# A change to a kernel

A Trainium2 kernel in raw Bass for eight cores. Each change is traced through the code before it is run; then its result is given, and at the end why.

## The inputs

From the reference program:

~~~python
kernel_name = 'mk_decoder_postln_d2_seqx_r8_97d042'
~~~

The reference program's inputs, by name, type and shape, before any split over the cores:

~~~text
x: float32 [32, 100, 256]
ctx_512: float32 [32, 1444, 64]
L0_attn_Wq: float32 [256, 256]
L0_attn_bq: float32 [256]
L0_attn_Wk: float32 [256, 256]
L0_attn_bk: float32 [256]
L0_attn_Wv: float32 [256, 256]
L0_attn_bv: float32 [256]
L0_attn_Wo: float32 [256, 256]
L0_attn_bo: float32 [256]
L0_xattn_Wq: float32 [256, 256]
L0_xattn_Wkv_expand: float32 [512, 64]
L0_xattn_Wout: float32 [256, 256]
L0_ffn_W1: float32 [1024, 256]
L0_ffn_W2: float32 [256, 1024]
L1_attn_w_norm: float32 [256]
L1_attn_w_qkv: float32 [384, 256]
L1_attn_w_out: float32 [256, 256]
L1_xattn_Wq: float32 [2048, 256]
L1_xattn_w_kc_q: float32 [16, 128, 192]
L1_xattn_w_kc_kv: float32 [16, 128, 64]
L1_xattn_W_qr: float32 [16, 192, 64]
L1_xattn_W_kr: float32 [16, 64, 64]
L1_xattn_Wo: float32 [256, 2048]
L1_ffn_w_gate: float32 [1024, 256]
L1_ffn_w_up: float32 [1024, 256]
L1_ffn_w_down: float32 [256, 1024]
~~~

## The kernel

This version passes the check below. Parts that the changes do not touch are left out, as marked.

~~~python
from contextlib import ExitStack
import numpy as np
import concourse.bass as bass
from concourse import mybir
F32 = mybir.dt.float32
F16 = mybir.dt.float16
BF16 = mybir.dt.bfloat16
ALU = mybir.AluOpType
ACT = mybir.ActivationFunctionType
AX = mybir.AxisListType
P = 128
CORES = 8
BY_BATCH = ("x", "ctx_512")
SLOTS = 4
HALF = SLOTS // 2
D = 256
DC = D // P
FF = 1024
FC = FF // P
LAT = 64
H0, HD0 = 16, 16
H1, KV1, HD1 = 32, 8, 8
HX, KX, QX, RX = 16, 128, 192, 64
QH = QX // 2
NKEY = 1444
NCH = 12
# ... lines 27 to 34 left out
HPB = 4
VROWS = P // HPB
SUM_ROW = HD0
NPIECE = 3
WSCALE = 64.0
UH = 4
UNITS = HX // UH
PAIRS = NCH // 2
CPIECE = NCH // NPIECE
# ... lines 44 to 56 left out
    return next(g for g, group in enumerate(GROUPS) if stage in group)
# ... lines 58 to 64 left out
        for stage in GROUPS[g]:
# ... lines 66 to 77 left out
def shape_constants(T):
# ... lines 79 to 92 left out
    cos1 = np.tile(np.concatenate([c, c], 1), (1, H1 + KV1)).astype(np.float32)
    sin1 = np.tile(np.concatenate([-s, s], 1), (1, H1 + KV1)).astype(np.float32)
# ... lines 95 to 102 left out
def decoder_kernel(nc, a):
    B, T, _ = a["x"].shape
    assert B == SLOTS and T <= P and HPB * T <= 512
    UQ = UH * T
    HU = UQ // 2
    with ExitStack() as ctx:
        def sb(name, shape, dt=F32):
            return ctx.enter_context(nc.sbuf_tensor(name, shape, dt))
        sems = {}
        def sem(name):
            if name not in sems:
                sems[name] = ctx.enter_context(nc.semaphore(name))
            return sems[name]
        ident = sb("ident_sb", [P, P])
        ident_b = sb("ident_b", [P, P], BF16)
        ident_h = sb("ident_h", [P, P], F16)
        ident_m = sb("ident_m", [P, P], F16)
        ones = sb("ones", [P, P])
        mhalf = sb("mhalf", [P, 1])
        eps = sb("eps", [P, 1])
        per_d = sb("per_d", [P, 1])
        minus = sb("minus", [P, 1])
        causal = sb("causal_sb", [T, T])
        mask = sb("mask", [T, HPB, T], BF16)
        rows0 = sb("rows0_sb", [P, P // HD0])
        rows1 = sb("rows1_sb", [P, P // PART1])
        picks0 = sb("picks0_sb", [P, HPB, HD0 + 1])
        picks1 = sb("picks1_sb", [P, HPB, HD1 + 1])
        cos1 = sb("cos1_sb", [T, (H1 + KV1) * HD1])
        sin1 = sb("sin1_sb", [T, (H1 + KV1) * HD1])
# ... lines 133 to 135 left out
        w_a0 = {k: w_a0_all[:, n] for n, k in enumerate(("Wq", "Wk", "Wv", "Wo"))}
# ... lines 137 to 141 left out
        w_f0a = sb("f0_W1", [P, DC, FF])
        w_f0b = sb("f0_W2", [P, FC, D])
        w_norm = sb("w_norm_sb", [T, D])
        NQKV = (H1 + 2 * KV1) * HD1
        w_qkv_i = sb("w_qkv_i", [P, DC, NQKV], BF16)
        w_out_i = sb("w_out_i", [P, DC, D], BF16)
        w_f1g, w_f1d = w_f0a, w_f0b
        w_f1u = w_a0_all[:].rearrange("p n c e -> p (n c e)").rearrange("p (c f) -> p c f", c=DC)
# ... lines 150 to 169 left out
        score_room = sb("scores", [P, SLOTS, HPB * T])
        scores = [score_room[0:T, j].rearrange("t (h k) -> t h k", h=HPB) for j in range(SLOTS)]
# ... lines 172 to 187 left out
        w_f1s = [[parts_room[:, (2 * n + low) * DC:(2 * n + low + 1) * DC, :] for low in range(2)] for n in range(2)]
# ... lines 189 to 199 left out
        keyT_hi = [b.bitcast(F16)[:, 0:NKEY] for b in hid_room]
        q_hl = [sb(f"q_hl{i}", [P, UQ], F16) for i in range(2)]
        q_hm = [sb(f"q_hm{i}", [LAT + 1, UQ], F16) for i in range(2)]
        q_odd = [sb(f"q_odd{i}", [P, HU], F16) for i in range(2)]
        pmax = sb("pmax", [T, UH, NPIECE])
# ... lines 205 to 228 left out
        wq_h, kckv_h, woT_h = [[w[:, lo:hi] for w in w128_h]
                               for lo, hi in ((0, D), (D, D + LAT), (D + LAT, D + LAT + D))]
# ... lines 231 to 243 left out
        def group_keys(j):
            return rot[j][:, H1 * HD1:].rearrange("t (g d) -> t g d", g=KV1).unsqueeze(2)\
                .broadcast_to([T, KV1, H1 // KV1, HD1])
# ... lines 247 to 250 left out
                    (w_out, a["L1_attn_w_out"].rearrange("(c p) e -> p c e", p=P))]
        x0_loads = [(w_x0kv, a["L0_xattn_Wkv_expand"]),
                    (w_x0q, a["L0_xattn_Wq"].rearrange("(c p) e -> p c e", p=P)),
                    (w_x0o, a["L0_xattn_Wout"].rearrange("(c p) e -> p c e", p=P))]
        f0_loads = [(w_f0a, a["L0_ffn_W1"].rearrange("(c p) e -> p c e", p=P)),
                    (w_f0b, a["L0_ffn_W2"].rearrange("(c p) e -> p c e", p=P))]
        rotary_loads = [(cosx, a["cosx"]), (sinx, a["sinx"]), (cos1, a["cos1"]), (sin1, a["sin1"]),
                        (w_norm, a["L1_attn_w_norm"].to_broadcast([T, D]))]
        late_loads = [(w_f1g[:], a["L1_ffn_w_gate"].rearrange("(c p) e -> p c e", p=P)),
                      (w_f1u, a["L1_ffn_w_up"].rearrange("(c p) e -> p c e", p=P)),
                      (w_f1d[:], a["L1_ffn_w_down"].rearrange("(c p) e -> p c e", p=P))]
        ROTATE_AT = [FRONT[FRONT.index(first) + n] for first in (("x0", H0 // HPB - 1, "turn"), ("a1", 0, "turn"))
                     for n in range(4)]
        ROTATE_STEPS = range(6, 30, 3)
        ROUND_AT = "hid_b"
        PREP_FROM = "ln3"
        PREP_TO = "out_a1"
        PREP_SLOTS = (1, 3)
        prep_points = [(stage, j) for stage, j in front_order() if j in PREP_SLOTS
# ... lines 270 to 275 stand in the diff
            eng.wait_ge(sem(name), j * R + r + 1)
        step_count = {"vector_step": 0, "pool_step": 0}
        def after_step(eng, name):
            step_count[name] += 1
            eng.wait_ge(sem(name), step_count[name])
        def need_round(eng, name, j, r, R):
            eng.wait_ge(half_sem(name, j), r * HALF + j % HALF + 1)
        FILL = {"x0_pause": 1, "oT1": 1, "ln3": 1, "normed": 2, "quant_x": 3, "quant_xT": 1, "qkv1": 1, "rope": 2, "low1": 3,
                "qT1": 1, "kT1": 1, "kT1_pause": 4, ("a1", 0, "scores"): 2, ("a1", 0, "turn"): 2, ("a1", 1, "scores"): 2,
                "quant_o": 3, "out_a1": 2}
        FILL_TURN, FILL_QUERY, FILL_MAX, FILL_ROW, FILL_CHUNK = 4, 4, 2, 4, 4
        EARLY_KEYS = {(("a1", 2 * n, "values"), SLOTS - 1): n for n in range(NPIECE)}
# ... lines 288 to 292 left out
        def need_nth(eng, name, j, tag, tags):
            if tags is XNORMS:
                eng.wait_ge(sem(name), norm_order.index((tag, j, 0)) + 1)
            else:
                eng.wait_ge(half_sem(name, j), tags.index(tag) * HALF + j % HALF + 1)
        def norm_sem(name, j):
            return sem(name) if name.startswith("xnorm") else half_sem(name, j)
        NU = SLOTS * UNITS
        NPAIR = NU * PAIRS
        SUM_OPS = PAIRS
        def added(g):
            U, p = divmod(g, PAIRS)
# ... lines 305 to 311 stand in the diff
        FFN = [("gate", 0), ("up", 0), ("gate", 1), ("up", 1)]
        def between(U, p):
# ... lines 314 to 320 stand in the diff
                uses.append([(FFN[p - 2][0], j - 1, FFN[p - 2][1])])
            if u == 2 and 0 < j < SLOTS - 1 and p == 1:
                uses.append([("down", j - 1, 0)])
            if u == UNITS - 2 and p in KEYS_AT and j < SLOTS - 1:
                uses.append([("keys", j + 1, KEYS_AT.index(p))])
            if p == 0 and u == UNITS - 2 and j + 1 < SLOTS:
                uses.append([("turn", j + 1, 0)])
            return uses
        def unit_items(g):
            U, p = divmod(g, PAIRS)
# ... lines 331 to 364 stand in the diff
            ends = [("front_end", j, 0) for j in range(SLOTS)]
            return ends[:1] + [("turn", 0, 0)] + late + [("query", 0, 0)] + ends[1:] \
                + maxima_of(0, 0, MAXIMA) + [("row", 0, 0), ("query", 1, 0)] \
                + [("chunk", 0, 0), ("chunk", 1, 0)]
# ... lines 369 to 374 left out
        ITEMS = opening() + [x for g in range(NPAIR) for x in unit_items(g)] + tail()
        norm_order = [item for item in ITEMS if item[0] in XNORMS]
        USES = ("keys", "query", "max", "row", "sums", "out", "flip", "gate", "up", "down", "turn")
        numbers = {x: n for n, x in enumerate(x for x in ITEMS if x[0] in USES and x[:2] != ("turn", 0))}
        BY_ACT = ("row",)
        act_count = {x: n + 1 for n, x in enumerate(x for x in numbers if x[0] in BY_ACT)}
        dve_count = {x: n + 1 for n, x in enumerate(x for x in numbers if x[0] not in BY_ACT)}
        def released(eng, item):
            if item in act_count:
                eng.wait_ge(sem("act_read"), act_count[item])
            else:
                eng.wait_ge(sem("dve_read"), dve_count[item])
        switch = ITEMS.index(("front_end", SLOTS - 1, 0))
        before, last_in, bank_of, first_use = {}, {}, {}, {}
        held = None
        FIRST_QUERY = ("query", 0, 0)
        before[FIRST_QUERY], first_use[FIRST_QUERY], bank_of[FIRST_QUERY] = [], [], SCORE[:1]
        for at, item in enumerate(ITEMS):
            if item == FIRST_QUERY:
                continue
            if item in numbers and item not in bank_of or item[0] == "out_begin":
# ... lines 396 to 409 left out
        def _(sp):
            sp.dma_start(xf_room[:], a["x"].rearrange("b t d -> t b d")).then_inc(sem("x_in"), 16)
            sp.dma_start(ctx_head[:], a["ctx_512"][:, 0:T, :].rearrange("b t d -> t b d")).then_inc(sem("x_in"), 16)
            sp.dma_start(ident[:], a["ident"]).then_inc(sem("x_in"), 16)
            def load(pairs, name):
                for dst, src in pairs:
                    sp.dma_start(dst[:], src).then_inc(sem(name), 16)
# ... lines 417 to 420 left out
            def load_head(h):
                i = h % 2
                if h >= 2:
                    sp.wait_ge(sem("head_weights_used"), h - 1)
                for dst, src in ((w128_h[i], a["head_w128"][h]), (w96_h[i], a["head_w96"][h]), (w64_h[i], a["head_w64"][h])):
                    sp.dma_start(dst, src).then_inc(sem(f"head_weights{i}"), 16)
# ... lines 427 to 430 left out
            sp.wait_ge(sem("tables_set"), 1)
            full = (KP - 1) * NCH
            for j in range(SLOTS):
                sp.dma_start(ctx_tok[j][0:KP - 1, :, :], a["ctx_512"][j, 0:full, :].rearrange("(p c) d -> p c d", c=NCH))\
                    .then_inc(sem("ctx_in"), 16)
                sp.dma_start(ctx_tok[j][KP - 1:KP, 0:LASTK, :], a["ctx_512"][j, full:NKEY, :]
                             .rearrange("(p c) d -> p c d", c=LASTK)).then_inc(sem("ctx_in"), 16)
            for h in range(2, HX):
                load_head(h)
            for j in (HALF - 1, SLOTS - 1):
                need(sp, "out_f0", j)
            for dst, src in late_loads:
                sp.dma_start(dst, src).then_inc(sem("late_weights"), 16)
            def repeat_keys(j):
                for k in range(NPIECE):
                    sp.wait_ge(sem("key_again"), j * NPIECE + k + 1)
                    lo, hi = chunk_at(k * CPIECE), chunk_at((k + 1) * CPIECE)
                    sp.dma_start(keyT_hi[j][LAT:P, lo:hi], keyT_hi[j][0:LAT, lo:hi]).then_inc(sem("key_twice"), 16)
            sp.wait_ge(sem("key_ones"), 1)
            for j in range(1, SLOTS):
                need_round(sp, "a1_scores", j, H1 // HPB - 1, H1 // HPB)
                sp.dma_start(keyT_lo[j][LAT:LAT + 1, :], keyT_lo[0][LAT:LAT + 1, :]).then_inc(sem("ones_again"), 16)
            repeat_keys(1)
            for j in range(SLOTS):
                if j + 2 < SLOTS:
                    repeat_keys(j + 2)
                need(sp, "final", j)
                sp.dma_start(a["out"][j], y[j][:]).then_inc(sem("stored"), 16)
            sp.wait_ge(sem("stored"), 16 * B)
        @block.tensor
        def _(pe):
            def mm(out, lhsT, rhs, start=True, stop=True):
                return nc.tensor.matmul(out, lhsT, rhs, start=start, stop=stop)
# ... lines 464 to 466 left out
            def fill(n):
                for _ in range(2 * n):
                    mm(psum[:, ACC, 0:2 * P], ident_b[:], filler)
# ... lines 470 to 513 left out
            def attention_round(j, stage):
                tag, r, half = stage
                heads, groups, hd, picks = (H0, H0, HD0, picks0) if tag == "x0" else (H1, KV1, HD1, picks1)
# ... lines 517 to 550 left out
            def front(j, stage):
# ... lines 552 to 565 left out
                elif stage == "kv_x0":
# ... lines 567 to 570 left out
                    mm(bank[0:T, DC * T:DC * T + D], ctx_headT[j][:], w_x0kv[:, D:2 * D]).then_inc(sem("kv_x0"), 1)
# ... lines 572 to 594 left out
                elif stage in ("hid_a", "hid_b"):
                    second = stage == "hid_b"
# ... lines 597 to 601 left out
                    feature_major(bank, w_f0a, xT[j], range(second * HPB, (second + 1) * HPB)).then_inc(half_sem("hid0", j), 1)
                elif stage == "out_f0":
                    need(pe, "gelu", j)
                    project(bank[0:T, 0:D], hid[j], w_f0b, FC).then_inc(sem("out_f0"), 1)
# ... lines 606 to 626 left out
            def project_heads(out, j, first, end):
                pe.wait_ge(sem("unit_out"), j * UNITS + end * UNITS // (HX // 2))
# ... lines 629 to 648 left out
            def score_chunk(n):
                U, c = divmod(n, NCH)
                j = U // UNITS
                if c == 0:
# ... lines 653 to 656 left out
                    pe.wait_ge(sem("q_again"), U + 1)
# ... lines 658 to 663 left out
                mm(out, keyT_lo[j][:, at:at + K], q_hm[U % 2][:], False, True).then_inc(sem("chunk_scores"), 1)
            def value_pair(g):
                U, p = divmod(g, PAIRS)
                pe.wait_ge(sem("chunk_exp"), (2 * g + 2))
                if p == 0 and U >= 1:
                    pe.wait_ge(sem("context_copied"), U)
# ... lines 670 to 676 left out
            def walk(items):
                for item in items:
# ... lines 679 to 690 left out
                    elif what == "out_begin":
# ... lines 692 to 706 left out
                    elif what == "query":
                        j, u = divmod(i, UNITS)
                        if u < 2 and j == 0:
                            need(pe, "xT4_sb", j)
                        elif u < 2:
                            released(pe, ("turn", j, 0))
                        for pair in range(UH // 2):
                            h = u * UH + 2 * pair
                            last = split_product(out[:, pair * T:(pair + 1) * T],
                                                 [[score_w[:, low, c, h:h + 2, :].rearrange("p h l -> p (h l)")
                                                   for c in range(DC)] for low in range(2)], xTx[j])
                        last.then_inc(sem("work_ready"), 1)
                        if i == 0:
                            fill(FILL_QUERY)
# ... lines 721 to 734 stand in the diff
                    elif what == "row":
                        pe.wait_ge(sem("umax"), (i + 1))
                        for h in range(UH):
                            last = mm(out[LAT:LAT + 1, h * T:(h + 1) * T], umax[:, h:h + 1], ident_m[0:T, 0:T])
                        last.then_inc(sem("work_ready"), 1)
                    elif what == "sums":
# ... lines 741 to 743 left out
                        else:
                            pe.wait_ge(sem("prob_sum"), i * SUM_OPS + PAIRS - 2)
                            pe.wait_ge(sem("chunk_exp"), 2 * NPAIR)
                            parts = [psums[:, 0], psums[:, 1], prob[(NPAIR - 1) % 4][:, 0], prob[(NPAIR - 1) % 4][:, 1]]
                        for n, part_of in enumerate(parts):
                            K = KP if n < 2 else chunk_keys(NCH - 1)
                            for half in range(2):
                                last = mm(out[half * LAT:(half + 1) * LAT, 0:HU], ones[0:K, 0:LAT],
                                          part_of[0:K, half * HU:(half + 1) * HU], n == 0, n == len(parts) - 1)
# ... lines 753 to 758 left out
                    elif what in ("gate", "up"):
                        released(pe, ("flip", i, 0))
                        pe.wait_ge(sem("w_split"), SPLITS)
                        for n in range(HPB):
                            m = k * HPB + n
                            last = split_product(out[:, n * T:(n + 1) * T],
                                                 [[w[:, c, m * P:(m + 1) * P] for c in range(DC)] for w in w_f1s[what == "up"]],
                                                 xTf)
                        last.then_inc(sem("work_ready"), 1)
                    elif what == "down":
                        pe.wait_ge(sem("late_weights"), 16 * len(late_loads))
# ... lines 770 to 775 left out
            for stage, j in front_order():
                if (stage, j) == (ROUND_AT, 0):
                    pe.wait_ge(sem("wabs"), 1)
                    mm(psum[:, 3, 0:2], ones[:], wstat[:, 0:2]).then_inc(sem("wabs_sum"), 1)
# ... lines 780 to 788 left out
        def _(act):
            def run(out, in_, func=ACT.Copy, **kw):
                return nc.scalar.activation(out, in_, func, **kw)
            def measure_weights():
                act.wait_ge(sem("a1_weights"), 16 * len(a1_loads))
                run(wtmp, w_qkv[:], ACT.Abs, accum_out=wstat[:, 0:1]).then_inc(sem("wabs_qkv"), 1)
                act.wait_ge(sem("wabs_qkv"), 1)
                run(wtmp[:, :, 0:D], w_out[:], ACT.Abs, accum_out=wstat[:, 1:2]).then_inc(sem("wabs"), 1)
            def prepare_head(n):
# ... lines 798 to 800 left out
                if third == 0:
                    act.wait_ge(sem("qrkr"), h + 1)
                    run(qrkr[i].rearrange("p c d -> p (c d)"), psum[0:QH, 1, 0:2 * LAT]).then_inc(sem("qrkr_sb"), 1)
                elif third == 1:
                    act.wait_ge(sem("cqk"), h + 1)
                    run(cqk[i], psum[:, 1, 2 * LAT:3 * LAT]).then_inc(sem("cqk_sb"), 1)
# ... lines 807 to 815 left out
            def front(j, stage):
                bank = front_bank[j]
                if isinstance(stage, tuple):
                    tag, r, half = stage
                    R, hd = (H0 // HPB, HD0) if tag == "x0" else (H1 // HPB, HD1)
                    if half == "values":
                        need_round(act, tag + "_values", j, r, R)
                        run(outT[j], bank[:, PVC:PVC + T]).then_inc(half_sem(tag + "_outT", j), 1)
                    elif half != "scores":
                        need_round(act, tag + "_turned", j, r, R + 1)
                        if half == "turn":
                            run(probsT[j][:], bank[0:T, 0:HPB * T].rearrange("p (h t) -> p h t", h=HPB), ACT.Exp,
                                scale=hd ** -0.5).then_inc(half_sem(tag + "_exp", j), 1)
# ... lines 829 to 833 left out
                elif stage in ("xT0", "xT1", "oT1", "xT2"):
# ... lines 835 to 837 left out
                    run(xT[j][:], two(bank)).then_inc(sem(stage + "_sb"), 1)
                elif stage == "qk0":
                    need(act, "qk0", j)
                    for n, bias in enumerate((0, 1)):
                        for c in range(DC):
                            z = bank[:, (n * DC + c) * T:(n * DC + c + 1) * T]
                            run(expq[j][:, n, c, :], z, ACT.Exp, bias=b_a0[:, bias, c:c + 1])
                            last = run(reluq[j][:, n, c, :], z, ACT.Relu, bias=b_a0[:, bias, c:c + 1])
                    last.then_inc(sem("exp_relu"), 1)
                elif stage == "kv_x0":
                    need(act, "kv_x0", j)
                    act.wait_ge(sem("tables_set"), 1)
                    run(kT0[j][:], two(bank)).then_inc(sem("kT0"), 1)
                    run(vaug[j][:, :, 0:HD0], bank[0:T, DC * T:DC * T + D].rearrange("p (h d) -> p h d", h=H0))\
                        .then_inc(sem("x0_v"), 1)
                elif stage == "q_x0":
                    need(act, "q_x0", j)
                    run(qT[j][:], two(bank)).then_inc(sem("x0_qT"), 1)
                elif stage == "hid_b":
                    if j % 2 == 1:
                        for i in (j - 1, j):
                            need(act, "grid", i)
                            run(hid[i][:], hid[i][:], ACT.Gelu_apprx_tanh).then_inc(sem("gelu"), 1)
                elif stage == "normed":
                    need(act, "ln3", j)
                    run(normed[j][:], xf[j][:], ACT.Square, accum_out=stat[j][:, 10:11]).then_inc(sem("squares"), 1)
                elif stage in ("quant_xT", "quant_oT"):
                    need(act, stage, j)
                    run(quantT[j][:], two(bank.bitcast(BF16))).then_inc(sem(stage + "_sb"), 1)
                elif stage == "rope":
                    need(act, "rotated", j)
                    q = rot[j][:, 0:H1 * HD1].rearrange("t (h d) -> t h d", d=HD1)
                    for s in (0, 2):
                        run(qparts[j][:, :, s, :], q)
                    for s in (0, 1):
                        last = run(kparts[j][:, :, s, :].rearrange("t (g r) d -> t g r d", g=KV1), group_keys(j))
                    last.then_inc(sem("high1"), 1)
                elif stage == "qT1":
# ... lines 876 to 881 stand in the diff
                    run(keyT_hi[j][0:LAT, lo:hi], w[0:LAT, 0:hi - lo]).then_inc(sem("key_again"), 1)
                    return
                run(keyT_hi[j][0:LAT, lo:hi], w[0:LAT, 0:hi - lo])
                run(keyT_hi[j][LAT:P, lo:hi], w[0:LAT, 0:hi - lo]).then_inc(sem("key_again"), 1)
# ... lines 886 to 889 left out
            def exp_chunk(n):
# ... lines 891 to 896 left out
                run(prob[g % 4][0:K, s, :], psum[0:K, SCORE[n % len(SCORE)], 0:UQ], ACT.Exp).then_inc(sem("chunk_exp"), 1)
            def walk(items):
                for item in items:
# ... lines 900 to 904 left out
                    elif what == "context":
                        act.wait_ge(sem("pairs_used"), (i + 1) * PAIRS)
                        u = i % UNITS
                        run(ctxn[u // 2][:, u % 2 * HU:(u % 2 + 1) * HU], psum[:, ACC, 0:HU]).then_inc(sem("context_copied"), 1)
                    elif what in ("ln5_end", "final_end"):
# ... lines 910 to 920 stand in the diff
                    elif what in ("turn", "keys", "query", "flip", "gate", "row"):
                        act.wait_ge(sem("work_ready"), numbers[item] + 1)
                        w = work_bank(item)
                        if what == "turn":
                            run(xTx[i][:, :, 0:T], two(w)).then_inc(sem("x_high"), 1)
                        elif what == "row":
                            run(q_hm[i % 2][LAT:LAT + 1, :], w[LAT:LAT + 1, 0:UQ]).then_inc(sem("act_read"), 1)
                        elif what == "keys":
                            copy_keys(i, k, w)
                        elif what == "query":
                            even, odd = w[0:LAT, 0:HU], w[LAT:P, 0:HU]
                            run(q_hl[i % 2][0:LAT, 0:HU], even, scale=1.0 / WSCALE)
                            run(q_odd[i % 2][LAT:P, :], odd, scale=1.0 / WSCALE)
                            run(q_hl[i % 2][0:LAT, HU:UQ], odd, scale=1.0 / WSCALE).then_inc(sem("q_high"), 1)
                        elif what == "flip":
                            run(xTf[:, :, 0:T], two(w)).then_inc(sem("f_high"), 1)
                        else:
                            run(fhid[:, k, :], w[:, 0:HPB * T], ACT.Tanh, scale=0.5 / WSCALE).then_inc(sem("tanh"), 1)
            for stage, j in front_order():
                if (stage, j) == (ROUND_AT, 0):
                    measure_weights()
                front(j, stage)
                if (stage, j) in PREPARE:
# ... lines 944 to 949 stand in the diff
            V = nc.vector
            dve.wait_ge(sem("x_in"), 48)
            dve.wait_ge(sem("tables"), 16 * len(table_loads))
            V.tensor_copy(ident_b[:], ident[:])
            V.tensor_copy(ident_h[:], ident[:])
            V.tensor_scalar(ident_m[:], ident[:], -1.0, None, ALU.mult)
            V.tensor_copy(mask[:], causal[:].unsqueeze(1).broadcast_to([T, HPB, T])).then_inc(sem("tables_made"), 1)
            def round_weights():
                dve.wait_ge(sem("wabs_sum"), 1)
                V.tensor_scalar(wstat[:, 2:3], psum[:, 3, 0:1], 1.0 / (D * NQKV), EPS, ALU.mult, ALU.max)
                V.tensor_scalar(wstat[:, 3:4], psum[:, 3, 1:2], 1.0 / (D * D), EPS, ALU.mult, ALU.max)\
# ... lines 961 to 963 left out
                V.tensor_scalar(wstat[:, 6:8], wstat[:, 2:4], 1.0 / 127.0, None, ALU.mult).then_inc(sem("wscale"), 1)
                dve.wait_ge(sem("wscale"), 3)
                dve.wait_ge(sem("wabs"), 1)
                for n, (w, wi, width) in enumerate(((w_qkv, w_qkv_i, NQKV), (w_out, w_out_i, D))):
                    t = wtmp[:, :, 0:width]
                    V.tensor_scalar(t, w[:], wstat[:, 4 + n:5 + n], MAGIC, ALU.mult, ALU.add).then_inc(sem("wround"), 1)
                    dve.wait_ge(sem("wround"), 3 * n + 1)
                    V.tensor_scalar(t, t, MAGIC, -1.0, ALU.subtract, ALU.max).then_inc(sem("wround"), 1)
# ... lines 972 to 974 left out
            def variance(j, tag, tags, name, t, st):
                V.bn_stats(st[:, 0:6], t[:]).then_inc(sem("vector_step"), 1)
                after_step(dve, "vector_step")
                V.bn_aggr(st[:, 6:8], st[:, 0:6]).then_inc(norm_sem(name + "_var", j), 1)
            def normalise(j, tag, tags, name, out, t, st):
                need_nth(dve, name + "_rstd", j, tag, tags)
                V.tensor_scalar(out[:], t[:], st[:, 6:7], st[:, 9:10], ALU.subtract, ALU.mult).then_inc(sem(tag), 1)
# ... lines 982 to 986 left out
            def attention_round(j, stage):
                tag, r, half = stage
                heads, hd = (H0, HD0) if tag == "x0" else (H1, HD1)
# ... lines 990 to 992 left out
                if half == "scores":
# ... lines 994 to 996 left out
                    V.tensor_tensor(scores[j][:], raw, rowmax[j][:].unsqueeze(2).broadcast_to([T, HPB, T]),
                                    ALU.subtract).then_inc(half_sem(tag + "_shifted", j), 1)
# ... lines 999 to 1008 left out
            def quantise(pair, src, col, tag):
# ... lines 1010 to 1019 left out
                V.tensor_scalar(both[:, :, 5:6], both[:, :, 4:5], 127.0, None, ALU.mult).then_inc(sem("vector_step"), 1)
# ... lines 1021 to 1025 left out
                for j in pair:
                    V.tensor_scalar(quant[j][:], src[j][:], MAGIC, 127.0, ALU.subtract, ALU.min).then_inc(sem(tag), 1)
            def front(j, stage):
# ... lines 1029 to 1035 left out
                elif stage == "v0":
                    need(dve, "v0", j)
                    need(dve, "phi", j)
                    for c in range(DC):
                        V.scalar_tensor_tensor(out=kv0[j][:, c, :], in0=bank[:, c * T:(c + 1) * T],
                                               scalar=b_a0[:, 2, c:c + 1], in1=reluq[j][:, 1, c, :],
                                               op0=ALU.add, op1=ALU.mult).then_inc(sem("phi_v"), 1)
# ... lines 1043 to 1059 left out
                elif stage in ("hid_a", "hid_b"):
                    half = int(stage == "hid_b")
# ... lines 1062 to 1085 left out
                elif stage == "rope":
                    need(dve, "rot_sin", j)
                    n = (H1 + KV1) * HD1
                    V.tensor_tensor(qkv[j][:, 0:n], qkv[j][:, 0:n], cos1[:], ALU.mult).then_inc(sem("vector_step"), 1)
# ... lines 1090 to 1098 left out
                elif stage == "kT1":
                    need(dve, "kT1", j)
                    V.tensor_copy(kpartsT[j][:], bank.bitcast(F16)[:, 0:H1 // HPB * T].rearrange("p (r t) -> p r t", t=T))\
                        .then_inc(sem("kT1_sb"), 1)
# ... lines 1103 to 1106 left out
                elif stage == "out_a1":
                    need(dve, "out_a1", j)
                    V.scalar_tensor_tensor(out=xf[j][:], in0=bank[0:T, 0:D], scalar=stat[j][:, 11:12],
                                           in1=xf[j][:], op0=ALU.mult, op1=ALU.add).then_inc(sem("vector_step"), 1)
                    after_step(dve, "vector_step")
                    variance(j, "ln4", NORMS, "norm", xf[j], stat[j])
            def prepare_head(n):
                h, third = divmod(n, 3)
                if third == 2:
                    dve.wait_ge(sem("head_high"), h + 1)
                    V.scalar_tensor_tensor(out=score_w[:, 1, :, h, :], scalar=WSCALE, in1=score_w[:, 0, :, h, :],
                                           in0=psum[:, 3, D:D + DC * LAT].rearrange("p (c d) -> p c d", c=DC),
                                           op0=ALU.mult, op1=ALU.subtract).then_inc(sem("head_stored"), 1)
# ... lines 1120 to 1124 left out
            def lower_keys(j, k, w):
                dve.wait_ge(sem("key_again"), j * NPIECE + k + 1)
                lo, hi = chunk_at(k * CPIECE), chunk_at((k + 1) * CPIECE)
                return V.tensor_tensor(keyT_lo[j][0:LAT, lo:hi], w[0:LAT, 0:hi - lo], keyT_hi[j][0:LAT, lo:hi],
                                       ALU.subtract)
            def walk(items):
                for item in items:
# ... lines 1132 to 1140 left out
                    elif what == "gate":
                        need(dve, "tanh", i, k, 2)
                        V.scalar_tensor_tensor(out=fhid[:, k, :], in0=fhid[:, k, :], scalar=1.0, in1=w[:, 0:HPB * T],
                                               op0=ALU.add, op1=ALU.mult).then_inc(sem("dve_read"), 1)
                    elif what == "up":
                        released(dve, ("gate", i, k))
                        V.scalar_tensor_tensor(out=fhid[:, k, :], in0=w[:, 0:HPB * T], scalar=0.5 / WSCALE ** 2, in1=fhid[:, k, :],
                                               op0=ALU.mult, op1=ALU.mult)\
                            .then_inc(sem("dve_read"), 1)
                    elif item == ("turn", 0, 0):
                        need(dve, "x_high", i)
                        lower(xTx[i], front_bank[0]).then_inc(sem("xT4_sb"), 1)
                    elif what == "turn":
                        need(dve, "x_high", i)
                        lower(xTx[i], w).then_inc(sem("dve_read"), 1)
# ... lines 1156 to 1166 stand in the diff
                    elif what == "keys":
                        lower_keys(i, k, w).then_inc(sem("dve_read"), 1)
                    elif what == "query":
                        dve.wait_ge(sem("q_high"), (i + 1))
                        for part, high, at in ((w[0:LAT, 0:HU], q_hl[i % 2][0:LAT, 0:HU], 0),
                                               (w[LAT:P, 0:HU], q_odd[i % 2][LAT:P, :], HU)):
                            low = V.scalar_tensor_tensor(out=q_hl[i % 2][LAT:P, at:at + HU], in0=part, scalar=1.0 / WSCALE,
                                                         in1=high, op0=ALU.mult, op1=ALU.subtract)
                        low.then_inc(sem("dve_read"), 1)
                        V.tensor_copy(q_hm[i % 2][0:LAT, :], q_hl[i % 2][0:LAT, :]).then_inc(sem("q_again"), 1)
                    elif what == "max":
# ... lines 1178 to 1184 stand in the diff
                            released(dve, item)
                            V.tensor_reduce(umax[:], pmax[:], AX.X, ALU.max).then_inc(sem("umax"), 1)
                    elif what == "sums":
                        if i >= 1:
                            dve.wait_ge(sem("unit_out"), i)
                        V.reciprocal(drec[:], w[:, 0:HU]).then_inc(sem("dve_read"), 1)
                        released(dve, item)
                        dve.wait_ge(sem("context_copied"), (i + 1))
                        u = i % UNITS
                        c = ctxn[u // 2][:, u % 2 * HU:(u % 2 + 1) * HU]
                        V.tensor_tensor(c, c, drec[:], ALU.mult).then_inc(sem("unit_out"), 1)
                    elif what == "out":
                        V.tensor_tensor(x[i][:], w[0:T, 0:D], x[i][:], ALU.add).then_inc(sem("dve_read"), 1)
                        released(dve, item)
# ... lines 1199 to 1213 left out
            walk(ITEMS)
        @block.gpsimd
        def _(pool):
            G = nc.gpsimd
            G.memset(ones[:], 1.0)
            G.memset(mhalf[:], -0.5)
            G.memset(eps[:], EPS)
            G.memset(minus[:], -1.0)
            G.memset(per_d[:], 1.0 / D).then_inc(sem("constants_set"), 1)
            for j in range(SLOTS):
                G.memset(vaug[j][:], 1.0)
                G.memset(qparts[j][:], 0.0)
                G.memset(kparts[j][:], 0.0)
            G.memset(ctx_room[:], 0.0).then_inc(sem("tables_set"), 1)
            pool.wait_ge(sem("tables"), 16 * len(table_loads))
            def root(j, tag, tags, name, st):
                need_nth(pool, name + "_var", j, tag, tags)
                G.tensor_tensor(st[:, 8:9], st[:, 7:8], eps[0:T, :], ALU.add).then_inc(sem("pool_step"), 1)
                after_step(pool, "pool_step")
                if tags is NORMS:
                    G.tensor_tensor(st[:, 9:10], st[:, 8:9], mhalf[0:T, :], ALU.pow).then_inc(norm_sem(name + "_rstd", j), 1)
                    return
                G.tensor_tensor(st[:, 9:10], st[:, 8:9], mhalf[0:T, :], ALU.pow).then_inc(sem("pool_step"), 1)
                after_step(pool, "pool_step")
                G.tensor_tensor(st[:, 10:11], st[:, 6:7], st[:, 9:10], ALU.mult).then_inc(sem("pool_step"), 1)
                after_step(pool, "pool_step")
                G.tensor_tensor(st[:, 11:12], st[:, 10:11], minus[0:T, :], ALU.mult).then_inc(norm_sem(name + "_rstd", j), 1)
            def block_keys(j, tag, r):
                heads, rows, blocks, keysT = (H0, rows0, kblock, kT0) if tag == "x0" else (H1, rows1, kblock1, kpartsT)
                per = rows.shape[1] // HPB
                if r >= 2:
                    need_round(pool, tag + "_scores", j, r - 2, heads // HPB)
                at = r % per * HPB
                G.tensor_tensor(blocks[j][:, r % 2, :, :],
                                keysT[j][:, r // per:r // per + 1, :].broadcast_to([P, HPB, T]),
                                rows[:, at:at + HPB].unsqueeze(2).broadcast_to([P, HPB, T]), ALU.mult)\
                    .then_inc(half_sem(tag + "_kblock", j), 1)
            def front(j, stage):
                if isinstance(stage, tuple):
                    tag, r, half = stage
                    if half == "scores" and r + 1 < (H0 if tag == "x0" else H1) // HPB:
# ... lines 1255 to 1258 left out
                elif stage in ("out_a0", "out_x0", "out_f0", "out_a1"):
                    tag = {"out_a0": "ln1", "out_x0": "ln2", "out_f0": "ln3", "out_a1": "ln4"}[stage]
                    root(j, tag, NORMS, "norm", stat[j])
                elif stage == "normed":
                    need(pool, "squares", j)
                    G.tensor_tensor(stat[j][:, 12:13], stat[j][:, 10:11], per_d[0:T, :], ALU.mult)\
                        .then_inc(sem("pool_step"), 1)
                    after_step(pool, "pool_step")
                    G.tensor_tensor(stat[j][:, 14:15], stat[j][:, 12:13], eps[0:T, :], ALU.add)\
                        .then_inc(sem("pool_step"), 1)
                    after_step(pool, "pool_step")
                    G.tensor_tensor(stat[j][:, 13:14], stat[j][:, 14:15], mhalf[0:T, :], ALU.pow)\
                        .then_inc(sem("rms"), 1)
                elif stage == "qkv1":
                    need(pool, "qkv1_sb", j)
                    n = (H1 + KV1) * HD1
# ... lines 1275 to 1277 left out
                    half = HD1 // 2
                    G.tensor_tensor(r3[:, :, 0:half], q3[:, :, half:HD1], s3[:, :, 0:half], ALU.mult)
                    G.tensor_tensor(r3[:, :, half:HD1], q3[:, :, 0:half], s3[:, :, half:HD1], ALU.mult)\
                        .then_inc(sem("rot_sin"), 1)
                    G.tensor_copy(vaug[j][:, 0:KV1, 0:HD1], qkv[j][:, n:].rearrange("t (g d) -> t g d", g=KV1))\
                        .then_inc(sem("a1_v"), 1)
# ... lines 1284 to 1289 stand in the diff
                if n == 0:
                    pool.wait_ge(sem("ctx_in"), 32 * SLOTS)
                    pool.wait_ge(sem("rotary"), 16 * len(rotary_loads))
                    if j > 0:
                        need(pool, "keys_rotated", j - 1)
                    G.tensor_tensor(keyrot[:, :, 0:half], ctx_tok[j][:, :, half:LAT], sx[:, :, 0:half], ALU.mult)
                elif n == 1:
                    G.tensor_tensor(keyrot[:, :, half:LAT], ctx_tok[j][:, :, 0:half], sx[:, :, half:LAT], ALU.mult)\
                        .then_inc(sem("keyrot"), 1)
                elif n == 2:
                    need(pool, "keyrot", j)
                    G.tensor_tensor(ctx_tok[j][:], ctx_tok[j][:], cosx[:].rearrange("p (c d) -> p c d", c=NCH),
                                    ALU.mult).then_inc(sem("key_cos"), 1)
                else:
                    need(pool, "key_cos", j)
                    G.tensor_tensor(key[j][:], ctx_tok[j][:], keyrot[:], ALU.add).then_inc(sem("keys_rotated"), 1)
            def add_probabilities(g):
                U, p = divmod(g, PAIRS)
                if p == 0 or g == NPAIR - 1:
                    return
                pool.wait_ge(sem("chunk_exp"), (2 * g + 2))
                if g > 1:
                    pool.wait_ge(sem("prob_sum"), (U * SUM_OPS + p - 1))
                K = chunk_keys(2 * p)
                old = prob[(g - 1) % 4] if p == 1 else psums
                G.tensor_tensor(psums[0:K, :, :], old[0:K, :, :], prob[g % 4][0:K, :, :], ALU.add)\
                    .then_inc(sem("prob_sum"), 1)
                if p == PAIRS - 1:
                    pool.wait_ge(sem("prob_sum"), (U * SUM_OPS + p))
                    if U >= 1:
                        pool.wait_ge(sem("work_ready"), numbers[("sums", U - 1, 0)] + 1)
                    G.tensor_tensor(ptotal[0:KP, :], psums[0:KP, 0, :], psums[0:KP, 1, :], ALU.add)\
                        .then_inc(sem("prob_sum"), 1)
            def walk(items):
                for item in items:
# ... lines 1325 to 1330 left out
                        add_probabilities(i)
                    elif what in ("ln5", "final"):
                        root(i, what, XNORMS, "xnorm", xstat[i])
            pieces = [(j, n) for j in range(SLOTS) for n in range(4)]
            for stage, slot in front_order():
# ... lines 1336 to 1341 stand in the diff
    from concourse.bass_utils import run_bass_kernel_spmd as _run
    v = {k: np.asarray(a) for k, a in inputs.items()}
    T = v["x"].shape[1]
    for k in ("L0_attn_Wq", "L0_attn_Wk", "L0_attn_Wv", "L0_attn_Wo", "L0_xattn_Wq", "L0_xattn_Wkv_expand",
              "L0_xattn_Wout", "L0_ffn_W1", "L0_ffn_W2", "L1_attn_w_qkv", "L1_attn_w_out", "L1_xattn_Wo",
              "L1_ffn_w_gate", "L1_ffn_w_up", "L1_ffn_w_down"):
# ... lines 1348 to 1362 left out
    for name, arr in v.items():
# ... lines 1364 to 1375 left out
~~~

## The check

Each version is built for the chip and then run in the instruction-level simulator with its race detector on. The run must end, and the outputs must be finite and agree with the reference within bounds. A version can fail by a data race, a semaphore race, a deadlock, NaN or inf, wrong values, a read of memory that it has not written, or a refusal by the build. The simulator fills memory that was never written with NaN and refuses most reads of bytes that still belong to an earlier tile. The race detector takes semaphore waits and drains, with what follows from them, as order. Queue order serves between TensorE's matmuls and transposes, except in the row-tile case below; on another engine it does not order a compute instruction's write after an earlier compute instruction's read, whatever the distance. It also counts as data races, when nothing orders them, two engines on one PSUM bank and 32-partition quadrant, reads included; two matmuls from different row tiles of one tiling mode into one bank and quadrant; and two Pool instructions in which different Q7 cores both read or both write the same 16 partitions, the cores being counted from each operand's start partition. A wait on an engine's compute instruction covers its earlier compute instructions. Most reads of SBUF or PSUM bytes last written under another tensor's name are refused, padding included.

## Change 1, to the kernel above

~~~diff
--- before.py
+++ after.py
@@ -270,6 +270,13 @@
                        and FRONT.index(PREP_FROM) <= FRONT.index(stage) < FRONT.index(PREP_TO)]
         PREPARE = {prep_points[n * len(prep_points) // (3 * HX)]: n for n in range(3 * HX)}
         assert len(PREPARE) == 3 * HX
+        SPLITS = 2 * DC * 2
+        SPLIT_IN = {(("a1", r, "scores"), SLOTS - 1): r for r in range(H1 // HPB)}
+        assert len(SPLIT_IN) == SPLITS
+        def split_piece(n):
+            which, c, half = n // (2 * DC), n // 2 % DC, n % 2
+            lo, hi = half * FF // 2, (half + 1) * FF // 2
+            return [w_f1s[which][low][:, c, lo:hi] for low in range(2)] + [(w_f1g, w_f1u)[which][:, c, lo:hi]]
         def half_sem(name, j):
             return sem(f"{name}_{'ab'[j // HALF]}")
         def need(eng, name, j, r=0, R=1):
@@ -305,7 +312,8 @@
             return U * SUM_OPS + max(p, 1)
         EARLY_HEADS = HX // 2 // UNITS * (UNITS - 1)
         MAXIMA = UH // 2 * NPIECE
-        MAX_AT = (0, 1, 3, 4, MAXIMA, MAXIMA, MAXIMA)
+        MAX_GROUP = 2
+        MAX_AT = (0, 2, 4, 4, MAXIMA, MAXIMA, MAXIMA)
         def maxima_of(U, lo, hi):
             return [("max", U, k) for k in range(lo, hi)]
         KEYS_AT = (0, 2, 4)
@@ -314,7 +322,7 @@
             uses = []
             j, u = divmod(U, UNITS)
             if U + 1 < NU:
-                uses += [maxima_of(U + 1, k, k + 1) for k in range(MAX_AT[p], MAX_AT[p + 1])]
+                uses += [maxima_of(U + 1, k, k + MAX_GROUP) for k in range(MAX_AT[p], MAX_AT[p + 1], MAX_GROUP)]
             if u == 1 and j > 0 and p == 1:
                 uses.append([("flip", j - 1, 0)])
             if u == 1 and 0 < j < SLOTS - 1 and 1 < p <= 1 + len(FFN):
@@ -331,34 +339,31 @@
             j, u = divmod(U, UNITS)
             uses = between(U, p)
             chunks = [("chunk", n, 0) for n in (2 * g + 2, 2 * g + 3) if n < NU * NCH]
-            late = [("out_begin", j, 0)] if g == NPAIR - 2 else []
-            if g in SPLIT_AT:
-                late.append(("split", SPLIT_AT.index(g), 0))
+            late = [("out_begin", j, 0)] if g == NPAIR - 1 else []
             if g in ROTATE_STEPS:
                 late.append(("rotate", 0, HALF * 4 + ROTATE_STEPS.index(g)))
             everything = [use for group in uses for use in group]
             pairs = [("pair", g - 1, 0), ("pair", g, 0)] if p % 2 else []
             if p < PAIRS - 1:
-                first, second, rest = uses[0] if uses else [], uses[1] if len(uses) > 1 else [], \
-                    [use for group in uses[2:] for use in group]
-                items = first + chunks + second if p == 0 else chunks[:1] + first + chunks[1:] + second + pairs
+                first, rest = uses[0] if uses else [], [use for group in uses[1:] for use in group]
+                if p == 0:
+                    items = first + chunks
+                elif p == 1:
+                    items = chunks + pairs + first
+                else:
+                    items = chunks + first + pairs
                 items += [("sums", U - 1, 0)] if p == 3 and U >= 1 else []
                 items += rest
                 items += [("query", U + 2, 0)] if p == PAIRS - 2 and U + 2 < NU else []
                 items += late
             else:
                 items = [("row", U + 1, 0)] if U + 1 < NU else []
+                items += pairs
                 items += [("out", j - 1, 0)] if u == 0 and j > 0 else []
-                items += pairs + chunks[:1] + [("context", U, 0)] + chunks[1:] + everything + late
+                items += chunks[:1] + [("context", U, 0)] + chunks[1:] + everything + late
             if j > 0 and (u, p) in NORM_AT and (j < SLOTS - 1 or NORM_AT[u, p].startswith("ln5")):
                 items.append((NORM_AT[u, p], j - 1, 0))
             return items
-        SPLITS = 2 * DC * 2
-        SPLIT_AT = [u * PAIRS + p for u in range(UNITS) for p in (PAIRS - 2, PAIRS - 1)]
-        def split_piece(n):
-            which, c, half = n // (2 * DC), n // 2 % DC, n % 2
-            lo, hi = half * FF // 2, (half + 1) * FF // 2
-            return [w_f1s[which][low][:, c, lo:hi] for low in range(2)] + [(w_f1g, w_f1u)[which][:, c, lo:hi]]
         NORM_AT = {(0, 5): "ln5", (1, 0): "ln5_end", (2, 2): "final", (2, 4): "final_end"}
         def opening():
             late = [("front", j, stage) for stage in LATE for j in range(HALF, SLOTS)]
@@ -721,14 +726,14 @@
                     elif what == "max":
                         j = i // UNITS
                         if k == 0:
-                            released(pe, ("query", i, 0))
+                            pe.wait_ge(sem("q_high"), i + 1)
                             if i % UNITS == 0 and j > 0:
                                 pe.wait_ge(sem("key_twice"), 16 * NPIECE * j)
                         heads, piece = k // NPIECE, k % NPIECE
                         lo, hi = chunk_at(piece * CPIECE), chunk_at((piece + 1) * CPIECE)
-                        for s in range(2):
-                            h = 2 * heads + s
-                            last = mm(out[0:T, s, 0:hi - lo], q_hl[i % 2][:, h * T:(h + 1) * T], keyT_hi[j][:, lo:hi])
+                        for s, q in enumerate((q_hl, q_odd)):
+                            rows = slice(s * LAT, (s + 1) * LAT)
+                            last = mm(out[0:T, s, 0:hi - lo], q[i % 2][rows, heads * T:(heads + 1) * T], keyT_hi[j][rows, lo:hi])
                         last.then_inc(sem("work_ready"), 1)
                         if i == 0:
                             fill(FILL_MAX)
@@ -876,6 +881,11 @@
                     need(act, "qT1", j)
                     run(qpartsT[j][:], bank.bitcast(F16)[:, 0:H1 // HPB * T].rearrange("p (r t) -> p r t", t=T))\
                         .then_inc(sem("qT1_sb"), 1)
+            def split_high(n):
+                high, low, w = split_piece(n)
+                need(act, "kT1_sb", SLOTS - 1)
+                act.wait_ge(sem("late_weights"), 16 * len(late_loads))
+                run(high, w, scale=WSCALE).then_inc(sem("w_high"), 1)
             def copy_keys(j, k, w):
                 lo, hi = chunk_at(k * CPIECE), chunk_at((k + 1) * CPIECE)
                 if j > 0:
@@ -910,11 +920,6 @@
                         tag, t = ("ln5", x[i]) if what == "ln5_end" else ("final", y[i])
                         need_nth(act, "xnorm_rstd", i, tag, XNORMS)
                         run(y[i][:], t[:], ACT.Identity, scale=xstat[i][:, 9:10], bias=xstat[i][:, 11:12]).then_inc(sem(tag), 1)
-                    elif what == "split":
-                        high, low, w = split_piece(i)
-                        need(act, "kT1_sb", SLOTS - 1)
-                        act.wait_ge(sem("late_weights"), 16 * len(late_loads))
-                        run(high, w, scale=WSCALE).then_inc(sem("w_high"), 1)
                     elif item == ("turn", 0, 0):
                         act.wait_ge(sem("xT4"), 1)
                         run(xTx[0][:, :, 0:T], two(front_bank[0])).then_inc(sem("x_high"), 1)
@@ -944,6 +949,8 @@
                     prepare_head(PREPARE[stage, j])
                 if (stage, j) in EARLY_KEYS:
                     early_keys(EARLY_KEYS[stage, j])
+                if (stage, j) in SPLIT_IN:
+                    split_high(SPLIT_IN[stage, j])
             walk(ITEMS)
         @block.vector
         def _(dve):
@@ -1156,11 +1163,6 @@
                     elif what == "flip":
                         need(dve, "f_high", i)
                         lower(xTf[:], w).then_inc(sem("dve_read"), 1)
-                    elif what == "split":
-                        dve.wait_ge(sem("w_high"), i + 1)
-                        high, low, w = split_piece(i)
-                        V.scalar_tensor_tensor(out=low, in0=w, scalar=WSCALE, in1=high, op0=ALU.mult, op1=ALU.subtract)\
-                            .then_inc(sem("w_split"), 1)
                     elif what == "down":
                         V.tensor_tensor(y[i][:], w[0:T, 0:D], y[i][:], ALU.add).then_inc(sem("dve_read"), 1)
                         released(dve, item)
@@ -1178,7 +1180,7 @@
                         heads, piece = k // NPIECE, k % NPIECE
                         if k == 0 and i > 0:
                             dve.wait_ge(sem("umax"), i)
-                        V.tensor_reduce(pmax[:, 2 * heads:2 * heads + 2, piece:piece + 1],
+                        V.tensor_reduce(pmax[:, heads:UH:UH // 2, piece:piece + 1],
                                         w[0:T, :, 0:chunk_at((piece + 1) * CPIECE) - chunk_at(piece * CPIECE)],
                                         AX.X, ALU.max).then_inc(sem("dve_read"), 1)
                         if k == MAXIMA - 1:
@@ -1284,6 +1286,11 @@
                 elif stage == "kT1":
                     need(pool, "kT1_sb", j)
                     block_keys(j, "a1", 0)
+            def split_low(n):
+                high, low, w = split_piece(n)
+                need(pool, "w_high", n)
+                G.scalar_tensor_tensor(out=low, in0=w, scalar=WSCALE, in1=high, op0=ALU.mult, op1=ALU.subtract)\
+                    .then_inc(sem("w_split"), 1)
             def rotate_keys(j, n):
                 half = LAT // 2
                 sx = sinx[:].rearrange("p (c d) -> p c d", c=NCH)
@@ -1336,6 +1343,8 @@
                 front(slot, stage)
                 if slot == HALF - 1 and stage in ROTATE_AT:
                     rotate_keys(*pieces[ROTATE_AT.index(stage)])
+                if (stage, slot) in SPLIT_IN:
+                    split_low(SPLIT_IN[stage, slot])
             walk(ITEMS)
 def kernel(**inputs):
     import concourse.bacc as _bacc
~~~

### Trace

1. Hunks in order.
 - SPLITS and split_piece move up. SPLIT_IN places eight splits at `("a1", r, "scores")`, slot 3, in the front phase.
 - MAX_GROUP = 2 and MAX_AT become (0,2,4,4,6,6,6). between() issues maxima in pairs.
 - unit_items() reorders chunks, pairs, max groups, row and out. out_begin moves to the last pair, and split items vanish.
 - PE "max" waits on `q_high` instead of the query's release, and multiplies 64-row halves of q_hl and q_odd by keyT_hi.
 - ACT gains split_high in the front phase and loses "split" in walk.
 - DVE loses "split", and pmax is written with stride UH//2.
 - Pool gains split_low, a scalar_tensor_tensor, in the front phase.

2. MAX_AT counts. MAXIMA = 4//2*3 = 6. p=0 gives range(0,2,2), so k=0,1. p=1 gives k=2,3. p=2 gives an empty range(4,4). p=3 gives k=4,5. p=4 and p=5 are empty. All six maxima occur once, before the row at p=5. opening() still issues maxima_of(0,0,6) for unit 0.

3. Operands of "max". The query writes even heads to q_hl[0:64, 0:HU] and odd heads to q_odd[64:128, 0:HU]. With heads=1, s=0 reads block 1 of q_hl, and s=1 reads block 1 of q_odd, which is odd head 1 and block 3 of the q_hl order. The DVE write `pmax[:, heads:UH:UH // 2, ...]` selects columns 1 and 3. The layouts agree. The maximum now leaves out the low parts of the queries, but it only shifts the exponent, and the sum divides by the same shift.

4. Do the two row tiles share a bank? s=0 uses rows 0-63 and s=1 uses rows 64-127. The output is indexed `out[0:T, s, 0:hi - lo]`. A piece holds four of the twelve chunks of 1444 keys, near 480 fp32. Two of those exceed the 512 fp32 of one bank, and since one matmul stays in one bank, s points at separate banks. The bank assignment itself is left out.

5. What did `released(pe, ("query", i, 0))` cover that q_high does not? Low rows of q_hl are no longer read by "max". For slot 0, keyT_hi[0] is written by ACT in copy_keys, both halves, called in the front phase before ACT reaches query 0. A wait on ACT's q_high covers these earlier ACT writes. For later slots `pe.wait_ge(sem("key_twice"), 16 * NPIECE * j)` remains. Score chunks still wait on q_again, which follows the DVE read of the query.

6. Can ACT overwrite q_odd for query i+2 while PE reads query i? ACT waits for work_ready of query i+2, and PE issued the maxima of unit i before that query. The wait covers the earlier matmuls on PE.

7. split_low ordering. `need(pool, "w_high", n)` waits n+1. PE waits `w_split` >= 8 before gate and up, and Pool's eighth increment follows w_high 8, so both halves are covered. The earlier tenants of parts_room are closed off by `need(act, "kT1_sb", SLOTS - 1)`, count 4, and Pool inherits that through w_high. The operands are SBUF, so Pool may touch them. Whether scalar_tensor_tensor is accepted on GpSimd the Trainium skill does not say.

8. Which waits does split_high bring into the front phase? `act.wait_ge(sem("late_weights"), 16 * len(late_loads))`, that is 48, first met by ACT at ("a1", 0, "scores"), slot 3. Who raises late_weights, and after what? SP issues late_loads only after

 `for h in range(2, HX): load_head(h)`

 and load_head has `sp.wait_ge(sem("head_weights_used"), h - 1)`. For h = 15 that is 14. So the late loads need fourteen heads to have used their weights.

9. When are fourteen heads used? PREPARE spreads 3*HX = 48 thirds evenly over prep_points, the stages from "ln3" up to but not including "out_a1", slots 1 and 3: `prep_points[n * len(prep_points) // (3 * HX)]`. Head 13 has n = 39 to 41, so its first third lies 81% of the way through the points. From SPLIT_IN and the stage names, a1 has eight rounds with scores, turn and values, at least 24 stages. About ten stages lie before a1 (ln3, normed, quant_x, quant_xT, qkv1, rope, low1, qT1, kT1, kT1_pause), and a few after it.

10. Position of the first split. Take about 36 stages, 72 points. At ("a1", 0, "scores"), slot 3, at least 23 later a1 stages of slot 3 remain, plus the tail. Even if slot 1 had finished all its points, about 46 of 72 would be past, near n = 30, head 10. With the slots in step it is near point 22, n = 14, head 4. Neither reaches n = 39. The exact FRONT list is left out, but the slot-3 remainder alone would have to be under a fifth of the points, needing over 60 stages per slot.

11. Could PE advance the heads without ACT? ACT's prepare_head runs in the same loop: `run(qrkr[i]..., psum[0:QH, 1, 0:2 * LAT])` gives qrkr_sb, and the cqk copy gives cqk_sb. These drain PSUM bank 1, which every head reuses, so PE's next heads need ACT. PE's a1 rounds of slot 3 also need ACT: the turn stage runs Exp on ACT and raises a1_exp. ACT's queue is in order, and it sits at late_weights before both.

12. Is there another path that raises late_weights? The only increment printed is on SP's late_loads. The lines left out near load_head come before the range(2, HX) loop, and the diff does not touch SP. The former split items stood in walk, after every prepare_head, so the same wait was harmless there.

13. The cycle: ACT at the first split_high waits for late_weights 48. SP cannot issue these loads until head_weights_used reaches 14. PE cannot use the remaining heads until ACT evacuates earlier ones in later stages. Pool in turn blocks on w_high 1.

14. Remaining places. out_begin at NPAIR-1 still comes before the tail. In p=5, pairs precede `("context", U, 0)`, which waits for pairs_used (U+1)*6, so that order holds. Moving pairs ahead of the max group at p=1 removes waits from their path rather than adding a cycle.

15. Weighing: the max rewrite closes. The Pool operand form is the only build doubt. The late_weights wait is met on every schedule, since it rests on queue order and semaphore counts. The forecast is a hang with ACT, SP and PE waiting on each other.

Verdict before the run: it deadlocks (chance of passing: 10 in 100).

### Result

The version was refused by the build.

~~~text
ValueError: I-7493: Engine Pool is invalid for TensorScalarPtr instruction. Must be DVE. A scalar_tensor_tensor runs only on the Vector engine (DVE), and the compiler refuses the program. Use nc.vector.scalar_tensor_tensor
  line 1380, in kernel: decoder_kernel(nc, args)
  line 1217, in decoder_kernel: @block.gpsimd
  line 1347, in _: split_low(SPLIT_IN[stage, slot])
  line 1292, in split_low: G.scalar_tensor_tensor(out=low, in0=w, scalar=WSCALE, in1=high, op0=ALU.mult, op1=ALU.subtract)\
~~~

## Trying a fix

Step 7 left open the form that I-7493 refuses: `G.scalar_tensor_tensor(` in `split_low` (line 1292), called at line 1347, sits on Pool, and this instruction belongs to DVE. The change moved it there from DVE's "split". No other printed Pool call has that form. The repair returns it to DVE, still in the eight `SPLIT_IN` stages, after `_shifted`, so turns do not wait for it. The refusal also hides steps 8 to 13: ACT waits for `late_weights` 48, while SP's loads follow `load_head(15)`, which needs `head_weights_used` 14. Moving the loads ahead of SP's head loads would rest on the left-out stage order. ACT can issue them itself in the first `split_high`, after `out_f0` of slot 3, whatever the heads have reached.

~~~diff
--- before.py
+++ after.py
@@ -445,6 +445,4 @@
             for j in (HALF - 1, SLOTS - 1):
                 need(sp, "out_f0", j)
-            for dst, src in late_loads:
-                sp.dma_start(dst, src).then_inc(sem("late_weights"), 16)
             def repeat_keys(j):
                 for k in range(NPIECE):
@@ -884,4 +882,8 @@
             def split_high(n):
                 high, low, w = split_piece(n)
+                if n == 0:
+                    need(act, "out_f0", SLOTS - 1)
+                    for dst, src in late_loads:
+                        act.dma_start(dst, src).then_inc(sem("late_weights"), 16)
                 need(act, "kT1_sb", SLOTS - 1)
                 act.wait_ge(sem("late_weights"), 16 * len(late_loads))
@@ -1004,4 +1006,6 @@
                     V.tensor_tensor(scores[j][:], raw, rowmax[j][:].unsqueeze(2).broadcast_to([T, HPB, T]),
                                     ALU.subtract).then_inc(half_sem(tag + "_shifted", j), 1)
+                    if (stage, j) in SPLIT_IN:
+                        split_low(SPLIT_IN[stage, j])
                 elif half != "turn" and r > 0:
                     need_round(dve, tag + "_kept", j, r - 1, R)
@@ -1014,4 +1018,9 @@
                                     sums[:, :, 0:hd], rs.unsqueeze(2).broadcast_to([T, HPB, hd]), ALU.mult)\
                         .then_inc(half_sem(tag + "_attn", j), 1)
+            def split_low(n):
+                high, low, w = split_piece(n)
+                need(dve, "w_high", n)
+                V.scalar_tensor_tensor(out=low, in0=w, scalar=WSCALE, in1=high, op0=ALU.mult, op1=ALU.subtract)\
+                    .then_inc(sem("w_split"), 1)
             def quantise(pair, src, col, tag):
                 both = stat_room[:, pair[0]:pair[-1] + 1, :]
@@ -1287,9 +1296,4 @@
                     need(pool, "kT1_sb", j)
                     block_keys(j, "a1", 0)
-            def split_low(n):
-                high, low, w = split_piece(n)
-                need(pool, "w_high", n)
-                G.scalar_tensor_tensor(out=low, in0=w, scalar=WSCALE, in1=high, op0=ALU.mult, op1=ALU.subtract)\
-                    .then_inc(sem("w_split"), 1)
             def rotate_keys(j, n):
                 half = LAT // 2
@@ -1344,6 +1348,4 @@
                 if slot == HALF - 1 and stage in ROTATE_AT:
                     rotate_keys(*pieces[ROTATE_AT.index(stage)])
-                if (stage, slot) in SPLIT_IN:
-                    split_low(SPLIT_IN[stage, slot])
             walk(ITEMS)
 def kernel(**inputs):
~~~

DVE accepts the instruction, and both eight-step counts stay whole. The loads no longer depend on any head, and `out_f0` 4 follows PE's reads of the old weights. DVE waits for `w_high` only after its `_shifted` increment, and ACT's split needs no later DVE work. The risks are readers of the reused rooms in left-out lines, and the bank assignment for the paired maxima, which the refused build has not tested. A pass is somewhat more likely than not. Chance of passing: 66 in 100.

The patched version passed the check.

The run confirms that the build accepts the instruction on DVE and that the two moves, of the instruction and of the loads, pass together; the patched version was not run on a chip. The patch cures the fault for the check. It gives up Pool as the place of the low halves. ACT now issues the late loads and waits for them at its first split, and "turns do not wait for it" holds only for that round's `_shifted`, since later DVE stages queue behind. Nor are the loads free of every head: ACT's queue is in order, so they still follow the `prepare_head` waits that ACT meets before its first split. They no longer depend on the heads prepared after it. Moving the loads was not tested alone.

## Why change 1 failed

The deciding rule is one of form, not of order: a `scalar_tensor_tensor` is a Vector engine instruction, and Pool cannot take it whatever its operands are. The rule comes from the builder, which applies it while the kernel is being traced, so no wait or count plays a part. Before the change the same expression stood in the DVE walk as `V.scalar_tensor_tensor`, which is legal. The change moved the work to another engine and kept the instruction.

On a chip. The build refuses this version, so no program exists and nothing reaches a chip.

The trace in hindsight. Step 7 met the failing line, left open whether Pool accepts it, and moved on; step 15 kept it only as a "build doubt". The printed code gave a hint before the run: each printed Pool compute instruction was a `tensor_tensor`, `tensor_copy` or `memset`, while each `scalar_tensor_tensor` stood on `V`. The builder refuses the program before any wait can count, so this doubt ranked above the hang.

Steps 8 to 13 argue for a deadlock that no run reached. Its basis holds in the printed lines: `late_loads` followed the whole `range(2, HX)` head loop. The exact points rest on estimated stage counts. The patched version issues these loads from ACT, so its pass does not show whether the old place would have hung. The verdict of step 15 named a deadlock as the outcome, and the outcome was a refusal by the build.

To carry over. When a change moves an instruction from the Vector engine to Pool, check first that this instruction form is allowed there; a `scalar_tensor_tensor` is not, and the build refuses it before any ordering question arises.
